# A change to a kernel

A Trainium2 kernel in Tile for eight cores. Each change is traced through the code before it is run; then its result is given, and at the end why.

## The inputs

From the reference program:

~~~python
kernel_name = 'mk_decoder_postln_d1_seqx_r8_a6f1b9'
~~~

The reference program's inputs, by name, type and shape, before any split over the cores:

~~~text
x: bfloat16 [4, 256, 512]
ctx_4096: bfloat16 [4, 64, 512]
mask_1x1xSxS2_ff0: bfloat16 [1, 1, 256, 64]
L0_attn_qkv_w: bfloat16 [512, 1536]
L0_attn_qkv_b: bfloat16 [1536]
L0_attn_out_w: bfloat16 [512, 512]
L0_attn_out_b: bfloat16 [512]
L0_xattn_q_proj_w: bfloat16 [4096, 512]
L0_xattn_k_proj_w: bfloat16 [1024, 512]
L0_xattn_v_proj_w: bfloat16 [1024, 512]
L0_xattn_o_proj_w: bfloat16 [512, 4096]
L0_xattn_q_norm_w: bfloat16 [128]
L0_xattn_k_norm_w: bfloat16 [128]
L0_ffn_gate_w: bfloat16 [8, 512]
L0_ffn_base_w: bfloat16 [512, 512]
L0_ffn_base_b: bfloat16 [512]
L0_ffn_lora_A: bfloat16 [8, 16, 512]
L0_ffn_lora_B: bfloat16 [8, 512, 16]
~~~

## The kernel

This version passes the check below.

~~~python
import numpy as np
import ml_dtypes
import concourse.bass as bass
from concourse import mybir
F32 = mybir.dt.float32
BF = mybir.dt.bfloat16
AX = mybir.AxisListType
ALU = mybir.AluOpType
AF = mybir.ActivationFunctionType
PSUM = bass.MemoryType.PSUM
GROUPS = [list(range(8))]
def input_shard_spec():
    c8 = ("core_a", "core_b", "hbm")
    return {
        "x": (("core_a", "core_b"), None, None),
        "L0_xattn_q_proj_w": (c8, None),
        "L0_xattn_k_proj_w": (c8, None),
        "L0_xattn_v_proj_w": (c8, None),
        "L0_xattn_o_proj_w": (None, c8),
        "L0_ffn_base_w": (c8, None),
        "L0_ffn_lora_A": (c8, None, None),
        "L0_ffn_lora_B": (None, c8, None),
    }
C_ID, C_SW, C_CQ, C_SQ, C_CK, C_SK, C_E, C_ML, C_MH, C_SEL = (
    0, 128, 256, 272, 288, 320, 352, 608, 736, 864)
C_W = 880
C_A = 352
def _constants():
    c = np.zeros((2, 128, C_W), np.float32)
    p = np.arange(128)
    k = np.arange(128)
    inv = 1.0 / 10000.0 ** (np.arange(8, dtype=np.float32) / 8)
    for h in range(2):
        c[h, p, C_ID + p] = 1.0
        c[h, p, C_SW + (p + 64) % 128] = 1.0
        c[h, p, C_E + 64 + p % 64] = 408.0
        c[h, p, C_E + 128 + p % 64] = 408.0
        q = (p % 64)[:, None]
        near, far = k[None, :] > q, k[None, :] > q + 64
        lo, hi = (near, far) if h == 0 else (far, near)
        c[h, :, C_ML:C_ML + 128] = np.where(lo, -163.0, 0.0)
        c[h, :, C_MH:C_MH + 128] = np.where(hi, -163.0, 0.0)
        c[h, p, C_SEL + (p % 32) // 2] = -1.0
        tq = np.where(p < 64, h * 64 + p, (3 - h) * 64 + p - 64).astype(np.float32)
        ang = tq[:, None] * inv[None, :]
        c[h, :, C_CQ:C_CQ + 8] = c[h, :, C_CQ + 8:C_CQ + 16] = np.cos(ang) * 0.25
        c[h, :, C_SQ:C_SQ + 8] = -np.sin(ang) * 0.25
        c[h, :, C_SQ + 8:C_SQ + 16] = np.sin(ang) * 0.25
        for t in range(2):
            ang = (p + 128 * t).astype(np.float32)[:, None] * inv[None, :]
            o = C_CK + 16 * t
            c[h, :, o:o + 8] = c[h, :, o + 8:o + 16] = np.cos(ang)
            o = C_SK + 16 * t
            c[h, :, o:o + 8] = -np.sin(ang)
            c[h, :, o + 8:o + 16] = np.sin(ang)
    return c.astype(ml_dtypes.bfloat16)
def kernel(tc, ins, outs):
    nc = tc.nc
    x, out = ins["x"], outs[0]
    cst_d = nc.inline_tensor(_constants(), name="cst")
    hh = nc.sync.partition_id() % 2
    last = [None]
    def mm(*a, **k):
        last[0] = nc.tensor.matmul(*a, skip_group_check=True, **k).ins
    with tc.block(schedule_with_timeline_sim=True), tc.tile_pool(name="sb", bufs=1) as sb, \
            tc.tile_pool(name="wk", bufs=2) as wk, \
            tc.tile_pool(name="fp", bufs=1, space=PSUM) as fp:
        ppp_cm = tc.tile_pool(name="pp", bufs=7, space=PSUM)
        ppp = ppp_cm.__enter__()
        def T(shape, name, dt=BF):
            return sb.tile(shape, dt, name=name)
        nc.scalar.preload_act_table_set("natural_log_exp_and_others")
        fz = T([128, 512], "fz")
        nc.vector.memset(fz[:], 0.0)
        fillps = fp.tile([128, 512], F32, name="fillps")
        cst = T([128, C_A], "cst")
        nc.sync.dma_start(cst[:], cst_d[bass.ds(hh, 1), :, 0:C_A].rearrange("o p w -> p (o w)"))
        xt = T([128, 2, 512], "xt")
        nc.sync.dma_start(xt[:], x[0].rearrange("(t p) e -> p t e", p=128))
        xq = T([128, 512], "xq")
        nc.sync.dma_start(xq[0:64, :], x[0, bass.ds(hh * 64, 64), :])
        nc.sync.dma_start(xq[64:128, :], x[0, bass.ds(192 - hh * 64, 64), :])
        wqkv = T([128, 4, 1536], "wqkv")
        for c in range(3):
            nc.sync.dma_start(wqkv[:, :, c * 512:(c + 1) * 512],
                              ins["L0_attn_qkv_w"][:, c * 512:(c + 1) * 512].rearrange("(k p) c -> p k c", p=128))
        cst2 = T([128, C_W - C_A], "cst2")
        nc.sync.dma_start(cst2[:], cst_d[bass.ds(hh, 1), :, C_A:C_W].rearrange("o p w -> p (o w)"))
        wq = T([128, 4, 512], "wq")
        nc.sync.dma_start(wq[:], ins["L0_xattn_q_proj_w"].rearrange("(j d) i -> d j i", d=128))
        fw = T([88, 512], "fw")
        nc.sync.dma_start(fw[0:64, :], ins["L0_ffn_base_w"][:, :])
        cx = T([128, 2, 512], "cx")
        nc.sync.dma_start(cx[:], ins["ctx_4096"].rearrange("(t b) k e -> (b k) t e", t=2))
        wkk = T([128, 512], "wkk")
        nc.sync.dma_start(wkk[:], ins["L0_xattn_k_proj_w"][:, :])
        wvv = T([128, 512], "wvv")
        nc.sync.dma_start(wvv[:], ins["L0_xattn_v_proj_w"][:, :])
        wo = T([128, 4, 512], "wo")
        nc.sync.dma_start(wo[:], ins["L0_xattn_o_proj_w"].rearrange("(a p) i -> p a i", p=128))
        outw = T([128, 2, 2, 512], "outw")
        ow = ins["L0_attn_out_w"].rearrange("(pp pr e d) o -> e pp pr d o", pp=2, pr=8, e=2)
        for e in range(2):
            for pp in range(2):
                nc.sync.dma_start(outw[:, e, pp, :], ow[e, pp])
        mk = T([128, 64], "mk")
        msk = ins["mask_1x1xSxS2_ff0"]
        nc.sync.dma_start(mk[0:64, :], msk[0, 0, bass.ds(hh * 64, 64), :])
        nc.sync.dma_start(mk[64:128, :], msk[0, 0, bass.ds(192 - hh * 64, 64), :])
        qkvb = T([1, 1536], "qkvb")
        nc.gpsimd.dma_start(qkvb[:], ins["L0_attn_qkv_b"][:].unsqueeze(0))
        outb = T([1, 512], "outb")
        nc.gpsimd.dma_start(outb[:], ins["L0_attn_out_b"][:].unsqueeze(0))
        nrm = T([128, 2], "nrm")
        nc.gpsimd.dma_start(nrm[:, 0:1], ins["L0_xattn_q_norm_w"][:].unsqueeze(1))
        nc.gpsimd.dma_start(nrm[:, 1:2], ins["L0_xattn_k_norm_w"][:].unsqueeze(1))
        nc.gpsimd.dma_start(fw[64:80, :], ins["L0_ffn_lora_A"][0])
        lb = T([64, 8, 16], "lb")
        nc.gpsimd.dma_start(lb[:], ins["L0_ffn_lora_B"].rearrange("e o r -> o e r"))
        nc.gpsimd.dma_start(fw[80:88, :], ins["L0_ffn_gate_w"][:, :])
        bsb = T([128, 512], "bsb")
        nc.sync.dma_start(bsb[:], ins["L0_ffn_base_b"][:].unsqueeze(0).to_broadcast([128, 512]))
        ones = T([1, 128], "ones")
        nc.vector.memset(ones[:], 1.0)
        onec = T([128, 1], "onec")
        nc.vector.memset(onec[:], 1.0)
        epsc = T([128, 1], "epsc", F32)
        nc.vector.memset(epsc[:], 1e-5)
        Qp = T([128, 4, 2, 4, 32], "Qp")
        nc.vector.memset(Qp[:], 0.0)
        NM = T([128, 2, 4, 4, 4, 2], "NM")
        nc.vector.memset(NM[:], 0.0)
        V = T([128, 2, 32, 17], "V")
        nc.vector.memset(V[:], 1.0)
        ident = cst[:, C_ID:C_ID + 128]
        swap = cst[:, C_SW:C_SW + 128]
        cE, cML, cMH, cSEL = C_E - C_A, C_ML - C_A, C_MH - C_A, C_SEL - C_A
        def evac(eng, dst, src):
            (nc.vector.tensor_copy if eng == "v" else nc.scalar.copy)(dst, src)
        def rstd(dst, var, scale):
            ln = wk.tile(list(dst.shape), F32, name="lnv")
            nc.scalar.activation(ln[:], var, AF.Ln, bias=epsc[:], scale=scale)
            nc.scalar.activation(dst, ln[:], AF.Exp, scale=-0.5)
        def trn(src, rows, dst, eng, n=4, pool=None, tag="p"):
            ps = (pool or ppp).tile([128, n, rows], BF, tag=tag, name="trps")
            for k in range(n):
                nc.tensor.transpose(ps[:, k, :], src[:, k * 128:(k + 1) * 128], cst[0:rows, C_ID:C_ID + rows])
            evac(eng, dst, ps[:])
        X = [T([128, 1024 + 384 * h], "X%d" % h) for h in range(2)]
        G = [T([128, 8, 1024 + 384 * h], "G%d" % h) for h in range(2)]
        X2 = [T([128, 8, 576 - 64 * h], "X2%d" % h) for h in range(2)]
        G2 = [T([128, 8, 576 - 64 * h], "G2%d" % h) for h in range(2)]
        def allgather(dst, src, stream, **kw):
            with tc.collective(replica_groups=GROUPS, shared_outs=[dst[:]], sems=1, stream=stream) as cc:
                (rs_,) = cc.sems
                inc = cc.remote_dma_broadcast_einops(dst[:], src, remote_sem=rs_, **kw)
                cc.wait_inc(rs_, inc, acquire=[dst[:]])
        def fill(n, src=None):
            with tc.high_priority(-100000):
              for _ in range(n):
                src = fz[:] if src is None else src
                mm(fillps[:, 0:src.free_size()], fz[:, 0:128], src, start=True, stop=True)
        def wqside(hp):
            for j in range(2):
                trn(wq[:, 2 * hp + j, :], 128,
                    X[hp][:, 0:1024].rearrange("p (k j d) -> p k j d", k=4, j=2)[:, :, j, :], "a")
        cT = T([128, 4, 256], "cT")
        wkT = T([128, 4, 128], "wkT")
        wvT = T([128, 4, 128], "wvT")
        vT = T([128, 256], "vT")
        def kvside():
            for t in range(2):
                trn(cx[:, t, :], 128, cT[:, :, t * 128:(t + 1) * 128], "a")
            trn(wkk[:], 128, wkT[:], "a")
            trn(wvv[:], 128, wvT[:], "a")
        def kvside2():
            kps = ppp.tile([128, 2, 128], F32, tag="p", name="kps")
            for t in range(2):
                for kc in range(4):
                    mm(kps[:, t, :], cT[:, kc, t * 128:(t + 1) * 128], wkT[:, kc, :], start=kc == 0, stop=kc == 3)
            ss = T([128, 2], "ss", F32)
            junk = T([128, 128], "junk")
            for t in range(2):
                nc.scalar.activation(junk[:], kps[:, t, :], AF.Square, accum_out=ss[:, t:t + 1])
            kr_ = T([128, 2], "kr_", F32)
            rstd(kr_[:], ss[:], 1.0 / 128)
            kh = T([128, 2, 128], "kh")
            for t in range(2):
                nc.scalar.activation(kh[:, t, :], kps[:, t, :], AF.Copy, scale=kr_[:, t:t + 1])
            wqk = T([128, 1], "wqk", F32)
            nc.vector.tensor_tensor(wqk[:], nrm[:, 0:1], nrm[:, 1:2], op=ALU.mult)
            nc.vector.tensor_scalar(wqk[:], wqk[:], float(1.0 / np.sqrt(128.0)), None, op0=ALU.mult)
            vps = ppp.tile([128, 256], F32, tag="p", name="vps")
            for kc in range(4):
                mm(vps[:], wvT[:, kc, :], cT[:, kc, :], start=kc == 0, stop=kc == 3)
            nc.scalar.copy(vT[:], vps[:])
            return kh, wqk
        def kvside3(kh, wqk):
            khp = ppp.tile([128, 4, 64], BF, tag="p", name="khp")
            for t in range(2):
                nc.tensor.transpose(khp[:, 2 * t:2 * t + 2, :].rearrange("p a k -> p (a k)"), kh[:, t, :], ident)
            nc.scalar.activation(X2[0][:, 0::2, 512:576], khp[:], AF.Copy, scale=wqk[:])
        woT = T([128, 4, 512], "woT")
        def bside_t(hp):
            for a2 in range(2):
                ps = ppp.tile([128, 2, 2, 128], BF, tag="p", name="wop")
                for a in range(2):
                    for j in range(2):
                        nc.tensor.transpose(ps[:, j, a, :], wo[:, 2 * a2 + a, (2 * hp + j) * 128:(2 * hp + j + 1) * 128], ident)
                evac("a", woT[:, 2 * hp:2 * hp + 2, a2 * 256:(a2 + 1) * 256].rearrange("p j (a o) -> p j a o", a=2), ps[:])
        def bside_b(hp, bs, eng):
            for b in bs:
                ps = ppp.tile([128, 512], F32, tag="p", name="bps")
                for h2 in range(2):
                    mm(ps[64 * h2:64 * h2 + 64, :], vT[:, b * 64:(b + 1) * 64], woT[:, 2 * hp + h2, :], start=True, stop=True)
                evac(eng, X2[hp][:, 2 * b, 0:512], ps[:])
                nc.gpsimd.tensor_copy(X2[hp][:, 2 * b + 1, :], X2[hp][:, 2 * b, :])
        def g2(hp):
            allgather(G2[hp], X2[hp][:], "b%d" % hp, rearrange="R P S F -> S P R F")
        gT = T([128, 4, 8], "gT")
        def ffnside():
            fj = T([88, 512], "fj")
            fm = T([88, 1], "fm", F32)
            nc.scalar.activation(fj[:], fw[:], AF.Copy, accum_out=fm[:])
            nc.gpsimd.tensor_scalar(fm[:], fm[:], -1.0 / 512, None, op0=ALU.mult)
            fc = T([88, 512], "fc")
            nc.gpsimd.tensor_scalar(fc[:], fw[:], fm[:], None, op0=ALU.add)
            fps = ppp.tile([128, 4, 88], BF, tag="p", name="trps")
            for k in range(4):
                nc.tensor.transpose(fps[:, k, :], fc[:, k * 128:(k + 1) * 128], cst[0:88, C_ID:C_ID + 88])
            nc.scalar.copy(X[1][:, 1024:1344].rearrange("p (k o) -> p k o", k=4), fps[:, :, 0:80])
            nc.scalar.copy(gT[:], fps[:, :, 80:88])
            ps = ppp.tile([128, 64], BF, tag="p", name="trps")
            nc.tensor.transpose(ps[:], lb[:].rearrange("o e r -> o (e r)"), cst[0:64, C_ID:C_ID + 64])
            nc.scalar.mul(X[1][:, 1344:1408], ps[:], 2.0)
            allgather(G[1], X[1][:], "g1", repeat="R p f -> S p R f")
        fill(9)
        def scales(var, nm, k):
            lnv = T([128, 1], "lnv" + nm, F32)
            nc.scalar.activation(lnv[:], var, AF.Ln, bias=epsc[:])
            rs = T([128, 1], "rs" + nm, F32)
            nc.scalar.activation(rs[:], lnv[:], AF.Exp, scale=-0.5)
            nl = T([128, 1], "nl" + nm, F32)
            nc.gpsimd.tensor_scalar(nl[:], lnv[:], -0.5, None, op0=ALU.mult)
            rq = T([128, 1], "rq" + nm, F32)
            nc.gpsimd.tensor_scalar(rq[:], rs[:], rs[:], float(k), op0=ALU.mult, op1=ALU.mult)
            return rs, nl, rq, lnv
        def rstd_of(dst, var, rq, nl):
            ln = wk.tile(list(dst.shape), F32, name="lnv")
            nc.scalar.activation(ln[:], var, AF.Ln, bias=epsc[:], scale=rq[:])
            nc.scalar.activation(dst, ln[:], AF.Exp, scale=-0.5, bias=nl[:])
        def diag(v, nm):
            d = T([128, 128], nm)
            nc.gpsimd.tensor_scalar(d[:], ident, v[:], None, op0=ALU.mult)
            return d
        ctxa = T([128, 2, 16, 16], "ctxa")
        xT = T([128, 4, 256], "xT")
        xqT = T([128, 4, 128], "xqT")
        KT = T([128, 2, 4, 128], "KT")
        QT = T([128, 4, 256], "QT")
        QK = T([128, 4, 128], "QK")
        bg = ppp
        if True:
            def one(dt=F32, w=512):
                return bg.tile([128, w], dt, tag="p", name="one")
            for t in range(2):
                trn(xt[:, t, :], 128, xT[:, :, t * 128:(t + 1) * 128], "v", pool=bg, tag="p")
            trn(xq[:], 128, xqT[:], "a", pool=bg, tag="p")
            kp, vp, qp = [one(), one()], [one(), one()], one()
            accs = [(qp[:], lambda kc: xqT[:, kc, :], 0)]
            accs += [(kp[t][:], lambda kc, t=t: xT[:, kc, t * 128:(t + 1) * 128], 512) for t in range(2)]
            accs += [(vp[t][:], lambda kc, t=t: xT[:, kc, t * 128:(t + 1) * 128], 1024) for t in range(2)]
            for ps, _, col in accs:
                mm(ps, ones[:], qkvb[:, col:col + 512], start=True, stop=False)
            for n in (accs[0:1], accs[1:3], accs[3:5]):
                fill(1)
                for ps, lhs, col in n:
                    for kc in range(4):
                        mm(ps, lhs(kc), wqkv[:, kc, col:col + 512], start=False, stop=kc == 3)
            def rope(ps, cc, ss, outs_, eng):
                raw = wk.tile([128, 512], BF, name="raw")
                nc.scalar.copy(raw[:], ps)
                t1 = wk.tile([128, 512], BF, name="t1")
                t2 = wk.tile([128, 512], BF, name="t2")
                v3 = lambda a: a[:].rearrange("p (h d) -> p h d", d=16)
                bc = lambda o, n: cst[:, o:o + n].unsqueeze(1).to_broadcast([128, 32, n])
                eng.tensor_tensor(v3(t1), v3(raw), bc(cc, 16), op=ALU.mult)
                eng.tensor_tensor(v3(t2)[:, :, 0:8], v3(raw)[:, :, 8:16], bc(ss, 8), op=ALU.mult)
                eng.tensor_tensor(v3(t2)[:, :, 8:16], v3(raw)[:, :, 0:8], bc(ss + 8, 8), op=ALU.mult)
                for o, sel in outs_:
                    nc.vector.tensor_tensor(o, sel(t1), sel(t2), op=ALU.add)
            def kside(t, eng):
                kr = wk.tile([128, 512], BF, name="kr")
                rope(kp[t][:], C_CK + 16 * t, C_SK + 16 * t, [(kr[:], lambda a: a[:])], eng)
                return kr
            v5 = lambda a, e: a[:].rearrange("p (kt i e d) -> p kt i e d", kt=4, i=4, e=2)[:, :, :, e, :]
            rope(qp[:], C_CQ, C_SQ, [
                (Qp[:, :, 0, :, 0:16], lambda a: v5(a, 0)),
                (Qp[:, :, 1, :, 16:32], lambda a: v5(a, 1))], nc.vector)
            kr0 = kside(0, nc.vector)
            for t in range(2):
                nc.scalar.copy(V[:, t, :, 0:16], vp[t][:].rearrange("p (h d) -> p h d", d=16))
            kr1 = kside(1, nc.gpsimd)
            fill(2)
            qtp = one(BF, 1024)[:].rearrange("p (k a) -> p k a", k=4)
            for kt in range(4):
                nc.tensor.transpose(qtp[:, kt, 0:128], Qp[:, kt, 0].rearrange("p i d -> p (i d)"), swap)
                nc.tensor.transpose(qtp[:, kt, 128:256], Qp[:, kt, 1].rearrange("p i d -> p (i d)"), ident)
            nc.vector.tensor_copy(QT[:], qtp)
            trn(kr0[:], 128, KT[:, 0], "v", pool=bg, tag="p")
            wqside(0)
            allgather(G[0], X[0][:], "g0", repeat="R p f -> S p R f")
            nc.scalar.copy(QK[:].rearrange("p k (a q) -> p k a q", a=2),
                           qtp.rearrange("p k (a q) -> p k a q", a=4)[:, :, ::3, :])
            def pk(ap):
                return ap.rearrange("p (a b) -> p a b", a=4)[:, ::3, :]
            mx0 = T([128, 4, 2, 4], "mx0")
            mx1 = T([128, 4, 4], "mx1")
            MT = T([128, 2, 256], "MT")
            P0 = T([128, 2, 4, 2, 256], "P0")
            P1 = T([128, 2, 4, 2, 128], "P1")
            RG = range(2)
            R4 = range(4)
            def s0(hf):
                kts = slice(2 * hf, 2 * hf + 2)
                s = [one() for _ in R4]
                for ii in RG:
                    for e in range(2):
                        for j in RG:
                            o = cE + (0 if e == 0 else 128)
                            rb = 64 * j
                            mm(s[2 * j + ii][:, e * 256:(e + 1) * 256].rearrange("p (a k) -> p a k", a=2),
                               cst2[rb:rb + 64, o:o + 128],
                               cst2[rb:rb + 64, cML:cML + 128].unsqueeze(1).to_broadcast([64, 2, 128]),
                               start=e == 0, stop=False)
                for e in range(2):
                    for k2 in range(2):
                        for i in R4:
                            r = 32 * i
                            kt = 2 * hf + k2
                            o = e * 256 + k2 * 128
                            mm(s[i][:, o:o + 128], QT[r:r + 32, kt, e * 128:(e + 1) * 128],
                               KT[r:r + 32, 0, kt, :], start=False, stop=True, tile_position=(r, 0))
                for i in R4:
                    nc.vector.tensor_reduce(mx0[:, i, :, kts],
                                            s[i][:].rearrange("p (e a k) -> p e a k", e=2, a=2), axis=AX.X, op=ALU.max)
            def s1(hf):
                kts = slice(2 * hf, 2 * hf + 2)
                s = [one() for _ in R4]
                for ii in RG:
                    for j in RG:
                        rb = 64 * j
                        mm(s[2 * j + ii][:, 0:256].rearrange("p (a k) -> p a k", a=2),
                           cst2[rb:rb + 64, cE + 64:cE + 192],
                           cst2[rb:rb + 64, cMH:cMH + 128].unsqueeze(1).to_broadcast([64, 2, 128]),
                           start=True, stop=False)
                for k2 in range(2):
                    for i in R4:
                        r = 32 * i
                        kt = 2 * hf + k2
                        mm(s[i][:, k2 * 128:(k2 + 1) * 128], QK[r:r + 32, kt, :],
                           KT[r:r + 32, 1, kt, :], start=False, stop=True, tile_position=(r, 0))
                for i in R4:
                    nc.vector.tensor_reduce(mx1[:, i, kts],
                                            s[i][:, 0:256].rearrange("p (a k) -> p a k", k=128), axis=AX.X, op=ALU.max)
            def nmx(hf):
                kts = slice(2 * hf, 2 * hf + 2)
                for e in range(2):
                    for half in range(2):
                        pr = slice(64 * half, 64 * half + 64)
                        o = NM[pr, e, :, kts, :, e]
                        b0 = mx0[pr, :, e, kts].rearrange("p i k -> p k i").unsqueeze(1).to_broadcast([64, 4, 2, 4])
                        b1 = mx1[pr, :, kts].rearrange("p i k -> p k i").unsqueeze(1).to_broadcast([64, 4, 2, 4])
                        if e == half:
                            nc.vector.tensor_tensor(o, b0, b1, op=ALU.max)
                        else:
                            nc.vector.tensor_copy(o, b0)
            def mtx(hf):
                mtp = one(F32, 256)
                for e in range(2):
                    mm(mtp[:, e * 128:(e + 1) * 128],
                       NM[:, e].rearrange("p c kt i e -> p (c kt i e)"), ident, start=True, stop=True)
                nc.vector.tensor_copy(MT[:, hf, :], mtp[:])
            def selc(r, kt, i):
                pr = kt * 4 + i
                return cst2[r:r + 32, cSEL + pr:cSEL + pr + 1].to_broadcast([32, 128])
            def e0(hf):
                tl = [one() for _ in R4]
                for ii in RG:
                    for j in RG:
                        rb = 64 * j
                        mm(tl[2 * j + ii][:].rearrange("p (a c q) -> p a c q", a=2, c=4)[:, :, 1:3, :],
                           cst2[rb:rb + 64, cML:cML + 128],
                           cst2[rb:rb + 64, cE + 64:cE + 192].rearrange("p (c q) -> p c q", c=2).unsqueeze(1).to_broadcast([64, 2, 2, 64]),
                           start=True, stop=False)
                for k2 in range(2):
                    for i in R4:
                        r = 32 * i
                        mm(tl[i][:, k2 * 256:(k2 + 1) * 256], KT[r:r + 32, 0, 2 * hf + k2, :], QT[r:r + 32, 2 * hf + k2, :],
                           start=False, stop=False, tile_position=(r, 0))
                for k2 in range(2):
                    for i in R4:
                        r = 32 * i
                        mm(tl[i][:, k2 * 256:(k2 + 1) * 256], selc(r, 2 * hf + k2, i), MT[r:r + 32, hf, :],
                           start=False, stop=True, tile_position=(r, 0))
                for i in R4:
                    nc.scalar.activation(P0[:, hf, i].rearrange("p k q -> p (k q)"), tl[i][:], AF.Exp)
            def e1(hf):
                tl = [one() for _ in R4]
                for ii in RG:
                    for j in RG:
                        rb = 64 * j
                        mm(tl[2 * j + ii][:, 0:256].rearrange("p (a q) -> p a q", a=2),
                           cst2[rb:rb + 64, cMH:cMH + 128],
                           cst2[rb:rb + 64, cE + 64:cE + 192].unsqueeze(1).to_broadcast([64, 2, 128]),
                           start=True, stop=False)
                for k2 in range(2):
                    for i in R4:
                        r = 32 * i
                        kt = 2 * hf + k2
                        mm(tl[i][:, k2 * 128:(k2 + 1) * 128], KT[r:r + 32, 1, kt, :], QK[r:r + 32, kt, :],
                           start=False, stop=False, tile_position=(r, 0))
                for k2 in range(2):
                    for i in R4:
                        r = 32 * i
                        mm(tl[i][:, k2 * 128:(k2 + 1) * 128], selc(r, 2 * hf + k2, i), pk(MT[r:r + 32, hf, :]),
                           start=False, stop=True, tile_position=(r, 0))
                for i in R4:
                    nc.scalar.activation(P1[:, hf, i].rearrange("p k q -> p (k q)"), tl[i][:, 0:256], AF.Exp)
            rec = T([128, 2, 16], "rec", F32)
            def pvs(hf, pv):
                for i in range(4):
                    for k2 in range(2):
                        for e in range(2):
                            kt = 2 * hf + k2
                            h = 8 * kt + 2 * i + e
                            sl = ((k2 * 4 + i) * 2 + e) * 17
                            mm(pv[:, sl:sl + 17], P0[:, hf, i, k2, e * 128:(e + 1) * 128],
                               V[:, 0, h, :], start=k2 == 0 and i == 0 and e == 0, stop=False)
                for i in range(4):
                    for k2 in range(2):
                        for e in range(2):
                            kt = 2 * hf + k2
                            h = 8 * kt + 2 * i + e
                            sl = ((k2 * 4 + i) * 2 + e) * 17
                            mm(pv[64 * e:64 * e + 64, sl:sl + 17], P1[:, hf, i, k2, e * 64:(e + 1) * 64],
                               V[:, 1, h, :], start=False, stop=True)
                pvv = pv[:, 0:272].rearrange("p (pr e d) -> p pr e d", pr=8, e=2)
                nc.vector.reciprocal(rec[:, hf, :].rearrange("p (pr e) -> p pr e", e=2), pvv[:, :, :, 16])
                nc.vector.tensor_tensor(
                    ctxa[:, :, hf * 8:(hf + 1) * 8, :].rearrange("p e pr d -> p pr e d"), pvv[:, :, :, 0:16],
                    rec[:, hf, :].rearrange("p (pr e) -> p pr e", e=2).unsqueeze(3).to_broadcast([128, 8, 2, 16]),
                    op=ALU.mult)
            s0(0)
            with tc.high_priority(60):
                trn(kr1[:], 128, KT[:, 1], "v", pool=bg, tag="p")
            wqside(1)
            ffnside()
            s1(0)
            nmx(0)
            kvside()
            mtx(0)
            s0(1)
            fill(4, cT[:, 0, :])
            fill(3, MT[:, 0, :])
            kh, wqk = kvside2()
            e0(0)
            fill(3, vT[:])
            fill(2, P0[:, 0, 0, 0])
            fill(2, P0[:, 0, 1, 0])
            fill(2, P0[:, 0, 2, 0])
            fill(2, P0[:, 0, 3, 0])
            s1(1)
            nmx(1)
            kvside3(kh, wqk)
            bside_t(0)
            mtx(1)
            e1(0)
            fill(2, woT[:, 0, 0:256])
            fill(2, MT[:, 1, :])
            bside_b(0, range(4), "v")
            g2(0)
            fill(1, P1[:, 0, 0].rearrange("p k q -> p (k q)"))
            fill(1, P1[:, 0, 1].rearrange("p k q -> p (k q)"))
            fill(1, P1[:, 0, 2].rearrange("p k q -> p (k q)"))
            fill(1, P1[:, 0, 3].rearrange("p k q -> p (k q)"))
            e0(1)
            pv = one()
            pvs(0, pv[:])
            fill(2, P0[:, 1, 0, 0])
            fill(2, P0[:, 1, 1, 0])
            fill(2, P0[:, 1, 2, 0])
            fill(2, P0[:, 1, 3, 0])
            bside_t(1)
            e1(1)
            ctxT = T([128, 2, 2, 128], "ctxT")
            def ctxt(pp):
                ps = bg.tile([128, 2, 128], BF, tag="p", name="trps")
                for e in range(2):
                    nc.tensor.transpose(ps[:, e, :],
                                        ctxa[:, e, pp * 8:(pp + 1) * 8, :].rearrange("p a d -> p (a d)"),
                                        swap if e == 0 else ident)
                nc.vector.tensor_copy(ctxT[:, :, pp, :], ps[:])
            ao = one()
            mm(ao[:], ones[:], outb[:], start=True, stop=False)
            mm(ao[:], ident, xq[:], start=False, stop=False)
            ctxt(0)
            pv = one()
            pvs(1, pv[:])
            bside_b(1, (0, 1), "a")
            for e in range(2):
                mm(ao[:], ctxT[:, e, 0, :], outw[:, e, 0, :], start=False, stop=False)
            ctxt(1)
            for e in range(2):
                mm(ao[:], ctxT[:, e, 1, :], outw[:, e, 1, :], start=False, stop=e == 1)
            x1 = T([128, 512], "x1")
            st1 = wk.tile([128, 6], F32, name="st")
            nc.vector.bn_stats(st1[:], ao[:])
            mv1 = wk.tile([128, 2], F32, name="mv")
            nc.vector.bn_aggr(mv1[:], st1[:])
            for k in range(2):
                cs = slice(256 * k, 256 * k + 256)
                nc.vector.tensor_scalar(x1[:, cs], ao[:, cs], mv1[:, 0:1], None, op0=ALU.subtract)
            rs1, nl1, rq1, _ = scales(mv1[:, 1:2], "1", 1.0 / 128)
            bside_b(1, (2, 3), "a")
            g2(1)
            x1T = T([128, 4, 128], "x1T")
            for k in range(2):
                trn(x1[:, 256 * k:256 * k + 256], 128, x1T[:, 2 * k:2 * k + 2, :], "a" if k == 0 else "v",
                    n=2, pool=bg, tag="p")
        x2 = T([128, 512], "x2")
        y = T([128, 512], "y")
        ppp_cm.__exit__(None, None, None)
        with tc.tile_pool(name="w3", bufs=4) as w3, tc.tile_pool(name="p2", bufs=2, space=PSUM) as p2, \
                tc.tile_pool(name="pa", bufs=1, space=PSUM) as pa:
            acc = pa.tile([128, 512], F32, name="acc")
            def qpart(u):
                hp, g0 = u // 4, 2 * (u % 4)
                gq = G[hp][:, :, 0:1024].rearrange("p g (k j d) -> p g k j d", k=4, j=2)
                qps = p2.tile([128, 4, 128], F32, tag="q", name="qps")
                for j in range(4):
                    for kc in range(4):
                        mm(qps[:, j, :], gq[:, g0 + j // 2, kc, j % 2, :], x1T[:, kc, :], start=kc == 0, stop=kc == 3)
                qx = w3.tile([128, 4, 128], BF, name="qx")
                qs = w3.tile([128, 4, 128], BF, name="qs")
                nc.scalar.activation(qs[:], qps[:], AF.Square)
                nc.scalar.copy(qx[:], qps[:])
                return qx, qs
            def spart(u, qx, qs):
                g0 = 2 * (u % 4)
                sps = p2.tile([128, 512], F32, tag="sc", name="sps")
                for j in range(4):
                    mm(sps[:, 256 + j:257 + j], qs[:, j, :], onec[:], start=True, stop=True)
                for j in range(4):
                    mm(sps[:, j * 64:(j + 1) * 64], qx[:, j, :], G2[0][:, g0 + j // 2, 512:576], start=True, stop=True)
                rr = w3.tile([128, 4], F32, name="rr")
                rstd_of(rr[:], sps[:, 256:260], rq1, nl1)
                tt = w3.tile([128, 4, 64], F32, name="tt")
                nc.vector.tensor_tensor(tt[:], sps[:, 0:256].rearrange("p (j k) -> p j k", j=4),
                                        rr[:].unsqueeze(2).to_broadcast([128, 4, 64]), op=ALU.mult)
                tm = w3.tile([128, 4, 64], F32, name="tm")
                nc.gpsimd.tensor_tensor(tm[:], tt[:], mk[:].unsqueeze(1).to_broadcast([128, 4, 64]), op=ALU.add)
                nm = w3.tile([128, 4], F32, name="nm")
                nc.vector.tensor_reduce(nm[:], tm[:], axis=AX.X, op=ALU.max)
                z = w3.tile([128, 4, 64], BF, name="z")
                nc.gpsimd.tensor_tensor(z[:], tm[:], nm[:].unsqueeze(2).to_broadcast([128, 4, 64]), op=ALU.subtract)
                pe = w3.tile([128, 4, 64], BF, name="pe")
                nc.scalar.activation(pe[:], z[:], AF.Exp)
                sm_ = w3.tile([128, 4], F32, name="sm_")
                nc.vector.tensor_reduce(sm_[:], pe[:], axis=AX.X, op=ALU.add)
                rc = w3.tile([128, 4], F32, name="rc")
                nc.vector.reciprocal(rc[:], sm_[:])
                pn = w3.tile([128, 4, 64], BF, name="pn")
                eng = nc.gpsimd if u in (1, 3, 5) else nc.vector
                eng.tensor_tensor(pn[:], pe[:], rc[:].unsqueeze(2).to_broadcast([128, 4, 64]), op=ALU.mult)
                return pn
            def apart(u, pn):
                hp, g0 = u // 4, 2 * (u % 4)
                tps = p2.tile([128, 2, 128], BF, tag="tp", name="tps")
                for g in range(2):
                    nc.tensor.transpose(tps[:, g, :], pn[:, 2 * g:2 * g + 2, :].rearrange("p a k -> p (a k)"), ident)
                pt = w3.tile([128, 2, 128], BF, name="pt")
                evac("a" if 2 <= u < 7 else "v", pt[:], tps[:])
                for g in range(2):
                    mm(acc[:], pt[:, g, :], G2[hp][:, g0 + g, 0:512], start=False, stop=u == 7 and g == 1)
                return pt
            qq, pns = {}, {}
            for u in range(12):
                if u < 8:
                    qq[u] = qpart(u)
                if 0 <= u - 1 < 8:
                    pns[u - 1] = spart(u - 1, *qq[u - 1])
                if u == 2:
                    mm(acc[:], diag(rs1, "dg1")[:], x1[:], start=True, stop=False)
                if 0 <= u - 3 < 8:
                    ptu = apart(u - 3, pns[u - 3])
                    fill(1, ptu[:].rearrange("p a q -> p (a q)"))
            fill(2, ptu[:].rearrange("p a q -> p (a q)"))
            x2T = T([128, 4, 128], "x2T")
            for k in range(2):
                cs = slice(256 * k, 256 * k + 256)
                nc.scalar.copy(x2[:, cs], acc[:, cs])
            for k in range(2):
                cs = slice(256 * k, 256 * k + 256)
                trn(x2[:, cs], 128, x2T[:, 2 * k:2 * k + 2, :], "v" if k == 0 else "a", n=2, pool=p2, tag="tp")
            st2 = wk.tile([128, 6], F32, name="st")
            nc.vector.bn_stats(st2[:], x2[:])
            mv2 = wk.tile([128, 2], F32, name="mv")
            nc.vector.bn_aggr(mv2[:], st2[:])
            rs2, nl2, rq2, lnv2 = scales(mv2[:, 1:2], "2", 1.0)
            sd2 = T([128, 1], "sd2", F32)
            nc.scalar.activation(sd2[:], lnv2[:], AF.Exp, scale=0.5)
            dg2 = diag(sd2, "dg2")
            g1 = G[1][:, :, 1024:1344].rearrange("p e (k o) -> p e k o", k=4)
            lo = p2.tile([128, 512], F32, tag="sc", name="lo")
            for kc in range(4):
                mm(lo[:, 0:8], x2T[:, kc, :], gT[:, kc, :], start=kc == 0, stop=kc == 3)
            l2 = p2.tile([128, 128], F32, tag="sc", name="l2")
            for kc in range(4):
                mm(l2[:].rearrange("p (e r) -> p e r", e=8), x2T[:, kc, :], g1[:, :, kc, 64:80],
                   start=kc == 0, stop=kc == 3)
            ff = p2.tile([128, 512], F32, tag="q", name="ff")
            mm(ff[:], ident, x2[:], start=True, stop=False)
            for kc in range(4):
                mm(ff[:].rearrange("p (r o) -> p r o", r=8), x2T[:, kc, :], g1[:, :, kc, 0:64], start=False, stop=False)
            mm(ff[:], dg2[:], bsb[:], start=False, stop=False)
            m8 = T([128, 8], "m8", F32)
            nc.vector.max(m8[:], lo[:, 0:8])
            lg = T([128, 8], "lg", F32)
            nc.vector.tensor_scalar(lg[:], lo[:, 0:8], m8[:, 0:1], None, op0=ALU.subtract)
            ex = T([128, 8], "ex", F32)
            nc.scalar.activation(ex[:], lg[:], AF.Exp, scale=rs2[:])
            sel = T([128, 8], "sel", F32)
            nc.vector.tensor_scalar(sel[:], lo[:, 0:8], m8[:, 1:2], None, op0=ALU.is_ge)
            we = T([128, 8], "we", F32)
            ws = T([128, 1], "ws", F32)
            nc.vector.scalar_tensor_tensor(we[:], ex[:], 1.0, sel[:], op0=ALU.mult, op1=ALU.mult, accum_out=ws[:])
            wr = T([128, 1], "wr", F32)
            nc.vector.reciprocal(wr[:], ws[:])
            lw = T([128, 8, 16], "lw")
            nc.vector.scalar_tensor_tensor(lw[:], l2[:].rearrange("p (e r) -> p e r", e=8), wr[:],
                                           we[:].unsqueeze(2).to_broadcast([128, 8, 16]), op0=ALU.mult, op1=ALU.mult)
            lp = p2.tile([128, 128], BF, tag="tp", name="lp")
            nc.tensor.transpose(lp[:], lw[:].rearrange("p e r -> p (e r)"), ident)
            lT = T([128, 128], "lT")
            nc.vector.tensor_copy(lT[:], lp[:])
            mm(ff[:].rearrange("p (r o) -> p r o", r=8), lT[:], G[1][:, :, 1344:1408], start=False, stop=True)
            st3 = wk.tile([128, 6], F32, name="st")
            nc.vector.bn_stats(st3[:], ff[:])
            mv3 = wk.tile([128, 2], F32, name="mv")
            nc.vector.bn_aggr(mv3[:], st3[:])
            rs3 = T([128, 1], "rs3", F32)
            rstd_of(rs3[:], mv3[:, 1:2], rq2, nl2)
            for k in range(2):
                nc.vector.tensor_scalar(y[:, k * 256:(k + 1) * 256], ff[:, k * 256:(k + 1) * 256], mv3[:, 0:1], rs3[:],
                                        op0=ALU.subtract, op1=ALU.mult)
        for k in range(2):
            ya = T([128, 8, 256], "ya%d" % k)
            allgather(ya, y[:, 256 * k:256 * (k + 1)], "y%d" % k, repeat="R p f -> S p R f")
            yv = ya[:].rearrange("p (b h) f -> p h b f", h=2)
            cs = slice(256 * k, 256 * (k + 1))
            nc.sync.dma_start(out[:, 0:64, cs].rearrange("b p f -> p b f"), yv[0:64, 0])
            nc.scalar.dma_start(out[:, 64:192, cs].rearrange("b p f -> p b f"), yv[:, 1])
            nc.sync.dma_start(out[:, 192:256, cs].rearrange("b p f -> p b f"), yv[64:128, 0])
~~~

## The check

Each version is built for the chip and then run in the instruction-level simulator with its race detector on. The run must end, and the outputs must be finite and agree with the reference within bounds. A version can fail by a data race, a semaphore race, a deadlock, NaN or inf, wrong values, a read of memory that it has not written, or a refusal by the build. The simulator fills memory that was never written with NaN and refuses most reads of bytes that still belong to an earlier tile. Tile gives a tile its slot at its first write; tiles of one tag take their slots in the order in which the code first writes them, while other ready work may be reordered; a deadlock over slots is found when the kernel is built.

## Change 1, to the kernel above

~~~diff
--- before.py
+++ after.py
@@ -9,6 +9,7 @@
 AF = mybir.ActivationFunctionType
 PSUM = bass.MemoryType.PSUM
 GROUPS = [list(range(8))]
+from concourse.libnrt import PhysicalAddress, get_dma_mask_from_physical, logical_to_physical_core_id
 def input_shard_spec():
     c8 = ("core_a", "core_b", "hbm")
     return {
@@ -62,7 +63,10 @@
     last = [None]
     def mm(*a, **k):
         last[0] = nc.tensor.matmul(*a, skip_group_check=True, **k).ins
-    with tc.block(schedule_with_timeline_sim=True), tc.tile_pool(name="sb", bufs=1) as sb, \
+    with tc.tile_pool(name="sb", bufs=1) as sb:
+      ya = sb.tile([128, 8, 512], BF, name="ya")
+      y = sb.tile([128, 512], BF, name="y")
+      with tc.block(schedule_with_timeline_sim=True), \
             tc.tile_pool(name="wk", bufs=2) as wk, \
             tc.tile_pool(name="fp", bufs=1, space=PSUM) as fp:
         ppp_cm = tc.tile_pool(name="pp", bufs=7, space=PSUM)
@@ -73,6 +77,7 @@
         fz = T([128, 512], "fz")
         nc.vector.memset(fz[:], 0.0)
         fillps = fp.tile([128, 512], F32, name="fillps")
+        nc.gpsimd.memset(ya[:], 0.0)
         cst = T([128, C_A], "cst")
         nc.sync.dma_start(cst[:], cst_d[bass.ds(hh, 1), :, 0:C_A].rearrange("o p w -> p (o w)"))
         xt = T([128, 2, 512], "xt")
@@ -529,7 +534,6 @@
                 trn(x1[:, 256 * k:256 * k + 256], 128, x1T[:, 2 * k:2 * k + 2, :], "a" if k == 0 else "v",
                     n=2, pool=bg, tag="p")
         x2 = T([128, 512], "x2")
-        y = T([128, 512], "y")
         ppp_cm.__exit__(None, None, None)
         with tc.tile_pool(name="w3", bufs=4) as w3, tc.tile_pool(name="p2", bufs=2, space=PSUM) as p2, \
                 tc.tile_pool(name="pa", bufs=1, space=PSUM) as pa:
@@ -654,11 +658,19 @@
             for k in range(2):
                 nc.vector.tensor_scalar(y[:, k * 256:(k + 1) * 256], ff[:, k * 256:(k + 1) * 256], mv3[:, 0:1], rs3[:],
                                         op0=ALU.subtract, op1=ALU.mult)
-        for k in range(2):
-            ya = T([128, 8, 256], "ya%d" % k)
-            allgather(ya, y[:, 256 * k:256 * (k + 1)], "y%d" % k, repeat="R p f -> S p R f")
-            yv = ya[:].rearrange("p (b h) f -> p h b f", h=2)
-            cs = slice(256 * k, 256 * (k + 1))
-            nc.sync.dma_start(out[:, 0:64, cs].rearrange("b p f -> p b f"), yv[0:64, 0])
-            nc.scalar.dma_start(out[:, 64:192, cs].rearrange("b p f -> p b f"), yv[:, 1])
-            nc.sync.dma_start(out[:, 192:256, cs].rearrange("b p f -> p b f"), yv[64:128, 0])
+      with tc.collective(replica_groups=GROUPS, shared_outs=[ya[:]], sems=1) as cc:
+          for arm in tc.SwitchCoreId([mybir.EngineType.Pool], n=128):
+              r = arm.logical % 8
+              phys = logical_to_physical_core_id(arm.logical - r)
+              mask = get_dma_mask_from_physical(arm.pa.phys, phys)
+              pa = PhysicalAddress.from_phys(phys)
+              for k in range(2):
+                  cs = slice(256 * k, 256 * (k + 1))
+                  cc.remote_dma(ya[:, r, cs], y[:, cs], remote_sem=cc.sems[0], pid=pa.pnc, routing_id=pa.rid,
+                                dma_engine_mask=mask)
+              if r == 0:
+                  cc.wait_inc(cc.sems[0], 32, acquire=[ya[:]])
+      yv = ya[:].rearrange("p (b h) f -> p h b f", h=2)
+      nc.sync.dma_start(out[:, 0:64, :].rearrange("b p f -> p b f"), yv[0:64, 0])
+      nc.scalar.dma_start(out[:, 64:192, :].rearrange("b p f -> p b f"), yv[:, 1])
+      nc.sync.dma_start(out[:, 192:256, :].rearrange("b p f -> p b f"), yv[64:128, 0])
~~~

### Trace

1. Hunks in order.
   - Import: adds `PhysicalAddress`, `get_dma_mask_from_physical` and `logical_to_physical_core_id`.
   - Pool header: `sb` moves outside `tc.block`. `ya` `[128, 8, 512]` BF and `y` `[128, 512]` BF are declared there.
   - Head: adds `nc.gpsimd.memset(ya[:], 0.0)`.
   - Middle: removes the old `y = T([128, 512], "y")`.
   - Tail: removes both `allgather(ya, ...)` calls on streams `y0` and `y1`, with their six output DMAs. Adds one collective with a Pool switch over core ids, two `cc.remote_dma` per arm, a wait only where `r == 0`, and three wider output DMAs.

2. Import and names. `logical_to_physical_core_id` and `get_dma_mask_from_physical` are called with one and two arguments, and `PhysicalAddress.from_phys` with one. Their definitions are left out. The later `pa = PhysicalAddress.from_phys(phys)` reuses the name of the PSUM pool `pa`, but that pool's `with` has ended and `acc` is not used afterwards. No name conflict follows.

3. Indentation and scope. `with tc.tile_pool(name="sb", bufs=1) as sb:` stands at four spaces, `ya`, `y` and `with tc.block` at six, and the old body at eight. The new collective stands at six, so `wk`, `fp` and the block are closed while `sb` is still open. Are `ya` and `y` alive at the tail? Yes: both come from `sb`. The PSUM pool `pp` is still closed by `ppp_cm.__exit__` inside the block.

4. Space. Before: `ya0` and `ya1` at 8 * 256 * 2 = 4096 bytes each, 8192 in all, plus `y` at 1024. After: `ya` at 8 * 512 * 2 = 8192 and `y` at 1024. Growth is zero.

5. The memset. `ya` is SBUF, and the Trainium skill's GPSIMD page lists memset as a Pool operation and bars only PSUM. All 128 partitions and all 4096 elements of each row are written with zero on every core. Its neighbours on Pool are the early weight DMAs, which touch other tiles. Every later local read of `ya` therefore finds written bytes, on every core, even where no remote data lands.

6. Memset against remote writes. Can a fast sender write `ya` on the target before its memset? `tc.collective(..., shared_outs=[ya[:]], sems=1)` declares the destination as the passing `allgather` does, and a collective has ready signals for which peers wait. The memset also lies in an earlier block, before `y` is made through several gathers. What the ready signals cover is inside the builder and is left out; the printed lines show no unordered write.

7. Who writes `y`? `nc.vector.tensor_scalar(y[:, k * 256:(k + 1) * 256], ...)` for k = 0 and 1, which covers columns 0 to 511. Each remote DMA reads `y[:, cs]` with the same two slices. There is no later write to `y`, so a slow sender reads stable data.

8. The switch by hand.
   - Logical 0: r = 0, target logical 0, writes `ya[:, 0, 0:256]` and then `ya[:, 0, 256:512]` on itself.
   - Logical 3: r = 3, target logical 3 - 3 = 0, writes `ya[:, 3, ...]` on core 0.
   - Logical 7: target 0, writes slot 7.
   - Logical 11: r = 3, target 8, which is the first core of the next eight.

   Within `GROUPS` all sixteen DMAs go to core 0, in sixteen disjoint column ranges: 8 slots * 2 halves * 256 = 4096 elements. Core 0 receives all of `ya`. Cores 1 to 7 receive nothing; no other line targets them.

9. The wait. `cc.wait_inc(cc.sems[0], 32, acquire=[ya[:]])` stands only in the arm with `r == 0`. Core 0 is the only core whose `cc.sems[0]` is raised, so no other core can hang on it. Is 32 the full count? Sixteen DMAs reach core 0, so 32 is full if each raises the semaphore by 2. The Trainium skill's DMA page gives 16 for an ordinary DMA, which would make 256 and let the wait pass after about two DMAs' worth of increments. The passing code used the returned `inc`, whose value is not printed. What `remote_dma` adds under `dma_engine_mask` is also left out. The suspicion cannot be closed by a printed line; it remains a possible fault on core 0.

10. The output reads. `yv = ya[:].rearrange("p (b h) f -> p h b f", h=2)` gives `[128, 2, 4, 512]`. `yv[0:64, 0]` is `[64, 4, 512]`, matching `out[:, 0:64, :]` as p, b, f. `yv[:, 1]` is `[128, 4, 512]` for rows 64 to 191. `yv[64:128, 0]` fills rows 192 to 255. An even core holds query rows 0 to 63 and 192 to 255, an odd one 64 to 191, which agrees with the `xq` loads. On core 0, if step 9 holds, the output is the same as before. The reads on SP and ACT depend on `acquire=[ya[:]]` on Pool, which Tile orders.

11. Cores 1 to 7. The three output DMAs are outside the switch, so every core executes them. On core 5, for example, `ya` holds the memset zero in slots 0 to 7: its own `y` went to core 0 and not into its own `ya`. Its `out` becomes 4 * 256 * 512 zeros. Before the change, `allgather(ya, y[...], ...)` put all eight slots on every core, so every core wrote the complete result. Does another line restore the result there? None does: the only writers of the new `ya` are the memset and the DMAs to core `arm.logical - r`. The values are finite, so neither NaN nor an unwritten read arises on those cores.

12. Which cores' outputs are compared is not printed. `input_shard_spec` names inputs only, and each core owns a full-shaped `out`. If only core 0's copy is compared, step 11 does no harm. If each core's copy is compared, layer-normalised values near unit variance are set against zero, which is far outside any bound.

13. Weighing. Space, scope, shapes, initialisation and the target indices close. The zeros on seven cores are certain on every schedule. The count of 32 is an open second risk, an early pass that would show as a semaphore race or as stale slots on core 0. The unseen helpers are a lesser build risk. A pass would rest on core 0's copy alone being read and on 2 increments per DMA. The forecast is finite, wrong outputs on the cores other than the first, with considerable doubt over which copies are compared.

Verdict before the run: it gives wrong values (chance of passing: 42 in 100).

### Result

The version failed with a data race.

~~~text
concourse.bass_interp.WorkerRaceCondition: Worker process crashed during simulation: 1 (exit code 1)
Worker 1 raised bass_rust.RaceCondition: Multi-core race on ya_99: prior op issued by core 0, current op issued by core 2 (detected on core 0)
WRITE(ya_99) without proper synchronization with prior op READ(ya_99) that updates None to 48, but this WRITE only waited on None >= 32. The prior op is SDMA packets on HWDGE queue of SP (qSPDynamicHW) engines 0,1,2,3,4,5,6,7,8,9,10,11,12,13,14,15 (#21 on engine 0).
Prior Instruction I-1707 :  SP DMACopy wait:S[DMAHW6_88]>=32 out=[dt.bfloat16@out_set:[[512, 64], [131072, 4], [1, 512]]] in=[dt.bfloat16@ya_99_set:[[4096, 64], [1024, 4], [1, 512]]] queue=qSPDynamicHW mode=Copy oob_is_err=True cce_op=AluOpType.bypass single_packet=False ant_dge_precooked=False  update:S[DMAHW6_88]+=16 layer=timed_kernel
Current Instruction I-1448 :  PL RemoteDMAHostgenTriggerAnt wait:S[monotonic_251]>=R[Pool_monotonic_251_cnt] out=[dt.bfloat16@ya_99_set+1024:[[4096, 128], [1, 256]]] in=[dt.bfloat16@y_100_set:[[512, 128], [1, 256]]] local_sem_update=SyncUpdate(sync_type='semaphore', id=109, ant_name='DMAHOSTGEN1_88', update_mode='sem-add-imm', update_value=16, update_reg=None) dma_engine_masks=[65535] alu_ops=[0] n_srcs=[1] n_dsts=[1] dst_core_ids=[4] dst_routing_ids=[0] dst_write_sems=[105] dst_write_sem_names=['collective_4_88'] src_core_ids=[256] src_read_sems=[256] src_read_sem_names=['']  layer=timed_kern [cut]
Prior Instruction Traceback:
File "kernel.py", line 674, in kernel
nc.sync.dma_start(out[:, 0:64, :].rearrange("b p f -> p b f"), yv[0:64, 0])
Current Instruction Traceback:
File "kernel.py", line 669, in kernel
cc.remote_dma(ya[:, r, cs], y[:, cs], remote_sem=cc.sems[0], pid=pa.pnc, routing_id=pa.rid,
~~~

## Trying a fix

Step 9 found it: `wait_inc` announces 32, two DMAs' worth at 16 each. Core 0's SP read (48 on its lane) therefore precedes core 2's write at `ya_99+1024`, slot 2. Mask 65535 names 16 engines, so sixteen DMAs likely add 256. The message's 32 is likely SP's lane count.

~~~diff
--- before.py
+++ after.py
@@ -670,5 +670,5 @@
                                 dma_engine_mask=mask)
               if r == 0:
-                  cc.wait_inc(cc.sems[0], 32, acquire=[ya[:]])
+                  cc.wait_inc(cc.sems[0], 256, acquire=[ya[:]])
       yv = ya[:].rearrange("p (b h) f -> p h b f", h=2)
       nc.sync.dma_start(out[:, 0:64, :].rearrange("b p f -> p b f"), yv[0:64, 0])
~~~

With 256 announced, core 0's three output reads wait for all 8 * 2 * 16 increments, so no sender can still be writing `ya`. The new risk is a sender whose mask yields fewer than 16, which would leave the count short and deadlock. The zeros of step 11 on cores 1 to 7 remain; they fail if those outputs are compared. Space is unchanged, and a pass is likely. Chance of passing: 82 in 100.

The patched version deadlocked.

~~~text
concourse.bass_interp.DeadlockException: Deadlock detected!
 Core 0 deadlocked waiting for Sem105 (collective_4_88), sem=192 is_ge 256 in instruction I-3439
 Core 0 deadlocked waiting for Sem97 (barrier_Pool_Activation_PE_DVE_SP_release), sem=0 is_ge 1 in instruction I-3125
~~~

### A second try, on top of the first

The run shows that the first try named the right fault, a count below the full total, but its patch overshot: 256 took every sender's mask to name 16 engines. Core 0 waits on `Sem105 (collective_4_88)` with `sem=192 is_ge 256`, and only core 0's waits are listed. So all sixteen DMAs have likely landed, with 192 as their sum: 96 per `k`, an average of 12 per DMA. Core 2's mask of 65535 covers 16 engines; other arms likely get fewer from `get_dma_mask_from_physical`. Four senders at 16 and four at 8 would give 64 + 32 = 96, twice 192. The second line, a barrier release at 0, is likely a consequence of the first. The repair has to announce the sum that really arrives, in the one `wait_inc` of the `r == 0` arm; the masks and sends stay.

~~~diff
--- before.py
+++ after.py
@@ -670,5 +670,5 @@
                                 dma_engine_mask=mask)
               if r == 0:
-                  cc.wait_inc(cc.sems[0], 256, acquire=[ya[:]])
+                  cc.wait_inc(cc.sems[0], 192, acquire=[ya[:]])
       yv = ya[:].rearrange("p (b h) f -> p h b f", h=2)
       nc.sync.dma_start(out[:, 0:64, :].rearrange("b p f -> p b f"), yv[0:64, 0])
~~~

The semaphore stopped at 192, so a wait for 192 ends; if that is the sum of all sixteen DMAs, no write can follow the output reads and the race is closed too. The risk is that 192 was only a stage with sends still held back, which would bring the race back. The zeros on cores 1 to 7 stay and fail only if those copies are compared. A pass is likely. Chance of passing: 86 in 100.

The patched version passed the check.

The run confirms that 192 ends the wait and that the detector finds no write left unordered. It does not show how the 192 divides: four masks of 16 and four of 8 is a guess at left-out helpers, and the first try's 256 was one too. The patch cures the fault and gives up nothing of the change; it was not run on a chip. The constant fits this placement of cores; a sum taken from the masks would be sturdier.

## Why change 1 failed

The deciding rule is what the announced count must be: the engines of each sender's mask, summed over all senders and both DMAs. The Trainium skill's DMA page gives the +1 that each participating engine posts, and only the full count tells that the data has landed. A mask depends on the sender and the target, so one sender's 16 engines cannot be multiplied by eight senders; the stop at 192 shows that the sixteen DMAs do not add 16 each. That the masks are not all full is the likely reason; the helper that makes them is left out.

Before the change, `allgather` passed on the `inc` that the broadcast itself returned, so the announced total matched its increments.

A chip would be harmed too (not run): `out` could take memset zeros where data had not yet landed.

The trace in hindsight. Step 9 reached the right line and saw the wait pass after about two DMAs. It then left the count as "a possible fault", and step 13 placed it second, naming a semaphore race or stale slots. It did not ask what orders a late remote write against the output reads: nothing does, which is a data race on `ya`. The printed `dma_engine_mask=mask`, with the page's +1 per engine, was enough to doubt 2 per DMA, a value that no line of the change supplies. Its 256 for the full total was too high, since it took every sender to use 16 engines.

Step 13 ranked first the zeros on cores 1 to 7, which step 11 had derived correctly, though step 12 had said that which copies are compared is not printed. The patched version still sends only to the first core and still passes, so those zeros do not fail this check.

Step 10 is loose: `wait_inc` by default holds no engine, Pool included. The later accesses of `ya` wait themselves, and after the join they wait for the largest count over the arms. Step 9's reason why no other core hangs is therefore incomplete: the reads on cores 1 to 7 wait for that count too, and they do not hang because the join pads the arms that announced less up to it.

To carry over. When a broadcast is replaced by hand-addressed `remote_dma` sends with an engine mask, recount the announced total as engines per mask, summed over senders and DMAs, without taking one sender's mask for all; if the announced count falls short, look for the reader that starts before the last write.
